# A change to a kernel

A Trainium2 kernel in raw Bass. Each change is traced through the code before it is run; then its result is given, and at the end why.

## The inputs

From the reference program:

~~~python
kernel_name = 'mk_cond_resid_d2_seqx_r8_fa2a04'
~~~

The reference program's inputs, by name, type and shape:

~~~text
x: float32 [64, 32, 256]
itok_B_1_198: int32 [64]
itok_B_0_7: int32 [64]
L0_cond_weights: float32 [200, 32, 32]
L1_cond_Wg: float32 [256, 1024]
L1_cond_Wu: float32 [256, 1024]
L1_cond_Wd: float32 [1024, 256]
L1_cond_Ag: float32 [8, 256, 16]
L1_cond_Bg: float32 [8, 16, 1024]
L1_cond_Au: float32 [8, 256, 16]
L1_cond_Bu: float32 [8, 16, 1024]
L1_cond_Ad: float32 [8, 1024, 16]
L1_cond_Bd: float32 [8, 16, 256]
~~~

## The kernel

This version passes the check below.

~~~python
from contextlib import ExitStack
import concourse.bass as bass
from concourse import mybir
from concourse.alu_op_type import AluOpType as ALU
F32 = mybir.dt.float32
F32R = mybir.dt.float32r
I32 = mybir.dt.int32
U32 = mybir.dt.uint32
ACT = mybir.ActivationFunctionType
HI, LO = 0, 1
PASSES = ((HI, HI), (HI, LO), (LO, HI))
def cond_lora_block(
    nc: bass.Bass,
    x: bass.AP,
    condition: bass.AP,
    adapter: bass.AP,
    w_cond: bass.AP,
    Wg: bass.AP,
    Wu: bass.AP,
    Wd: bass.AP,
    Ag: bass.AP,
    Bg: bass.AP,
    Au: bass.AP,
    Bu: bass.AP,
    Ad: bass.AP,
    Bd: bass.AP,
    out: bass.AP,
):
    B, C, H = x.shape
    S = w_cond.shape[0]
    I = Wg.shape[1]
    N, _, R = Ag.shape
    P = 128
    TB = P // C
    TILES = B * C // P
    GT = 4
    T = GT * P
    GROUPS = TILES // GT
    GB = GT * TB
    HK = H // P
    Q = I // P
    WCH = 4
    WC = I // WCH
    QC = Q // WCH
    NR = N * R
    assert NR == P and T == 512 and TB * C == P and H == 256
    AC = 2 * HK + Q
    D_ROWS, K_ROWS = N * Q, N * HK
    WDP = Q // 4
    tiles_of = lambda ap: ap.rearrange("b c t -> (b c) t").rearrange("(j p) t -> p j t", p=P)
    x_dram = tiles_of(x)
    out_dram = tiles_of(out)
    w_rows = w_cond.rearrange("s c d -> (s c) d")
    with ExitStack() as ctx:
        def sb(name, shape, dt):
            return ctx.enter_context(nc.sbuf_tensor(name, shape, dt))
        def sem(name):
            return ctx.enter_context(nc.semaphore(name))
        ident = sb("ident", [P, P], F32)
        eye_c = sb("eye_c", [P, C], F32)
        p_index = sb("p_index", [P, 1], F32)
        c_index = sb("c_index", [P, 1], F32)
        cond_bc = sb("cond_bc", [P, B], I32)
        adapter_bc = sb("adapter_bc", [P, B], I32)
        w_row_index = sb("w_row_index", [P, TILES], U32)
        mask_d = sb("mask_d", [P, B], F32)
        mask_ge = sb("mask_ge", [P, B], F32)
        mask = sb("mask", [P, B], F32)
        x_raw = sb("x_raw", [P, GT, H], F32)
        w_gathered = sb("w_gathered", [P, TILES, C], F32)
        mix = sb("mix", [P, GT, P], F32)
        x1 = [sb(f"x1_{s}", [P, HK, T], F32R) for s in ("hi", "lo")]
        x1_whole = sb("x1_whole", [P, HK, T], F32)
        x1_rows = sb("x1_rows", [P, GT, H], F32)
        w_raw = [sb(f"w_raw_{m}", [P, HK, I], F32) for m in ("g", "u")]
        w_gu = [[sb(f"w_{m}_{s}", [P, HK, I], F32R) for s in ("hi", "lo")] for m in ("g", "u")]
        wd = [sb(f"wd_{s}", [P, Q, H], F32R) for s in ("hi", "lo")]
        a_rows = sb("a_rows", [D_ROWS + 2 * K_ROWS, P, R], F32)
        a_t = [sb(f"a_t_{s}", [P, AC, N, R], F32R) for s in ("hi", "lo")]
        b_raw = sb("b_raw", [P, 2 * I + H], F32)
        b_all = [sb(f"b_{s}", [P, 2 * I + H], F32R) for s in ("hi", "lo")]
        z32 = sb("z32", [P, 2, T], F32)
        table_warm = sb("table_warm", [P, 1], F32)
        z = [[sb(f"z_{m}_{s}", [P, T], F32R) for s in ("hi", "lo")] for m in ("g", "u")]
        zd = [sb(f"zd_{s}", [P, T], F32R) for s in ("hi", "lo")]
        h32 = sb("h32", [P, 2, T], F32)
        h = [sb(f"h_{s}", [P, Q, T], F32R) for s in ("hi", "lo")]
        out_sb = sb("out_sb", [P, GT, H], F32)
        bank = [ctx.enter_context(nc.psum_tensor(f"bank{i}", [P, 512], F32)) for i in range(8)]
        ps_gate, ps_up, ps_out, ps_misc = bank[0:2], bank[2:4], bank[4:6], bank[6:8]
        wd_raw = w_raw[0][:, :, :].rearrange("p k n -> p (k n)").rearrange("p (q n) -> p q n", q=Q)
        cond_in = sem("cond_in")
        adapter_in = sem("adapter_in")
        x_in = sem("x_in")
        a_gu_in = sem("a_gu_in")
        a_d_in = sem("a_d_in")
        w_in = [sem(f"w_in{c}") for c in range(WCH)]
        b_in = [sem(f"b_in_{m}") for m in ("g", "u", "d")]
        wd_in = sem("wd_in")
        first_gathered = [sem(f"first_gathered{j}") for j in range(GT)]
        gathered = [sem(f"gathered{g}") for g in range(1, GROUPS)]
        consts_ready = sem("consts_ready")
        index_const_ready = sem("index_const_ready")
        ident_memset = sem("ident_memset")
        index_ready = sem("index_ready")
        eye_ready = sem("eye_ready")
        mix_zeroed = sem("mix_zeroed")
        warm_zeroed = sem("warm_zeroed")
        mask_step = sem("mask_step")
        mask_ready = sem("mask_ready")
        mix_ready = sem("mix_ready")
        a_gu_turned = sem("a_gu_turned")
        a_gu_hi_ready = sem("a_gu_hi_ready")
        a_gu_ready = sem("a_gu_ready")
        a_d_turned = sem("a_d_turned")
        a_d_hi_ready = sem("a_d_hi_ready")
        a_d_ready = sem("a_d_ready")
        w_hi_ready = sem("w_hi_ready")
        first_w_ready = sem("first_w_ready")
        w_ready = sem("w_ready")
        b_hi_ready = sem("b_hi_ready")
        b_ready = [sem(f"b_ready_{m}") for m in ("g", "u", "d")]
        wd_hi_ready = sem("wd_hi_ready")
        wd_ready = sem("wd_ready")
        mixed = sem("mixed")
        x1_hi_ready = sem("x1_hi_ready")
        x1_ready = sem("x1_ready")
        z_done = sem("z_done")
        z_masked = sem("z_masked")
        z_hi_ready = sem("z_hi_ready")
        z_ready = [sem(f"z_ready_{m}") for m in ("g", "u")]
        gate_up_done = sem("gate_up_done")
        silu_done = sem("silu_done")
        h_done = sem("h_done")
        h_hi_ready = sem("h_hi_ready")
        h_ready = sem("h_ready")
        x1_whole_ready = sem("x1_whole_ready")
        x1_rows_ready = sem("x1_rows_ready")
        zd_done = sem("zd_done")
        zd_masked = sem("zd_masked")
        zd_hi_ready = sem("zd_hi_ready")
        zd_ready = sem("zd_ready")
        out_done = sem("out_done")
        out_copied = sem("out_copied")
        out_stored = [sem(f"out_stored{b}") for b in range(2)]
        BLOCKS = (P // 32) ** 2
        block = ctx.enter_context(nc.Block())
        def group_mask(g):
            return mask[:, bass.ds(g * GB, GB)].unsqueeze(2).to_broadcast([P, GB, C])
        def by_batch(ap):
            return ap.rearrange("p (b c) -> p b c", c=C)
        def a_turned_gu(m):
            v = ps_out[0][:, :].rearrange("p (r m n c) -> p m n c r", m=2, n=N, c=HK)
            return v[:, m]
        def a_place_gu(s, m):
            return a_t[s][:, m * HK:(m + 1) * HK, :, :].rearrange("p c n r -> p n c r")
        def a_turned_d(half):
            return ps_out[1 - half][:, :].rearrange("p (r n c) -> p n c r", n=N, c=Q)
        def a_place_d(s, half):
            v = a_t[s][:, 2 * HK:, :, half * R // 2:(half + 1) * R // 2]
            return v.rearrange("p c n r -> p n c r")
        def b_lo(eng, ops, m):
            at = slice(m * I, min((m + 1) * I, 2 * I + H))
            eng.wait_ge(b_hi_ready, m + 1)
            ops.tensor_tensor(b_all[LO][:, at], b_raw[:, at], b_all[HI][:, at].bitcast(F32),
                              ALU.subtract).then_inc(b_ready[m], 1)
        def z_lo(eng, ops, g, m):
            eng.wait_ge(z_hi_ready, 2 * g + m + 1)
            ops.tensor_tensor(z[m][LO][:, :], z32[:, m, :], z[m][HI][:, :].bitcast(F32),
                              ALU.subtract).then_inc(z_ready[m], 1)
        @block.sync
        def _(sp):
            sp.dma_start(cond_bc[:, :], condition.partition_broadcast(P)).then_inc(cond_in, 16)
            sp.dma_start(x_raw[:, :, :], x_dram[:, 0:GT, :]).then_inc(x_in, 16)
            def load_a(row, A):
                n_rows = A.shape[0] * A.shape[1] // P
                sp.dma_start(a_rows[row:row + n_rows, :, :],
                             A.rearrange("n t r -> (n t) r").rearrange("(e p) r -> e p r", p=P))\
                  .then_inc(a_d_in if row == 0 else a_gu_in, 16)
            def load_w(c):
                for m, W in enumerate((Wg, Wu)):
                    sp.dma_start(w_raw[m][:, :, c * WC:(c + 1) * WC],
                                 W.rearrange("(k p) n -> p k n", p=P)[:, :, c * WC:(c + 1) * WC]
                                 ).then_inc(w_in[c], 16)
            load_a(D_ROWS, Ag)
            load_a(D_ROWS + K_ROWS, Au)
            load_w(0)
            for j in range(GT):
                sp.wait_ge(first_gathered[j], 16)
            for m, Bm in enumerate((Bg, Bu)):
                sp.dma_start(b_raw[:, m * I:(m + 1) * I],
                             Bm.rearrange("n r i -> (n r) i")).then_inc(b_in[m], 16)
            load_w(1)
            load_a(0, Ad)
            load_w(2)
            load_w(3)
            sp.dma_start(b_raw[:, 2 * I:], Bd.rearrange("n r i -> (n r) i")).then_inc(b_in[2], 16)
            def load_x(g):
                tile = g * GT
                sp.dma_start(x_raw[:, :, :], x_dram[:, bass.ds(tile, GT), :]).then_inc(x_in, 16)
            sp.wait_ge(mixed, HK)
            load_x(1)
            sp.wait_ge(first_w_ready, 2)
            sp.wait_ge(w_ready, 2 * (WCH - 1))
            sp.dma_start(wd_raw, Wd.rearrange("(q p) n -> p q n", p=P)).then_inc(wd_in, 16)
            def store(g):
                for b in range(2):
                    sp.wait_ge(out_copied, 2 * g + b + 1)
                    sp.dma_start(out_dram[:, bass.ds(g * GT + 2 * b, 2), :],
                                 out_sb[:, 2 * b:2 * b + 2, :]).then_inc(out_stored[b], 16)
            with sp.Fori(2, GROUPS) as ahead:
                store(ahead - 2)
                sp.wait_ge(mixed, HK * ahead)
                for b in range(2):
                    sp.wait_ge(out_stored[b], 16 * ahead - 16)
                load_x(ahead)
            store(GROUPS - 2)
            store(GROUPS - 1)
            for b in range(2):
                sp.wait_ge(out_stored[b], 16 * GROUPS)
        @block.gpsimd
        def _(pool):
            nc.gpsimd.iota(p_index[:, :], [[0, 1]], base=0, channel_multiplier=1,
                           allow_small_or_imprecise_dtypes=True).then_inc(index_const_ready, 1)
            for q in range(TB):
                pool.wait_ge(index_const_ready, q + 1)
                nc.gpsimd.iota(c_index[q * C:(q + 1) * C, :], [[0, 1]], base=0, channel_multiplier=1,
                               allow_small_or_imprecise_dtypes=True).then_inc(index_const_ready, 1)
            pool.wait_ge(index_const_ready, 1 + TB)
            nc.gpsimd.memset(ident[:, :], 0.0).then_inc(ident_memset, 1)
            pool.wait_ge(ident_memset, 1)
            nc.gpsimd.affine_select(out=ident[:, :], in_=ident[:, :], compare_op=ALU.not_equal, fill=1.0,
                                    base=0, pattern=[[-1, P]], channel_multiplier=1
                                    ).then_inc(consts_ready, 1)
            def gather(first, n):
                for j in range(first, first + n):
                    nc.gpsimd.indirect_dma_start(
                        w_gathered[:, j, :], None, w_rows,
                        bass.IndirectOffsetOnAxis(ap=w_row_index[:, j:j + 1], axis=0),
                    ).then_inc(first_gathered[j] if j < GT else gathered[j // GT - 1], 16)
            pool.wait_ge(index_ready, TB)
            gather(0, GT)
            def x1_sum(g):
                pool.wait_ge(x1_ready, HK * g + HK)
                nc.gpsimd.tensor_tensor(x1_whole[:, :, :], x1[HI][:, :, :].bitcast(F32),
                                        x1[LO][:, :, :].bitcast(F32), ALU.add).then_inc(x1_whole_ready, 1)
            for m in range(2):
                pool.wait_ge(w_hi_ready, m + 1)
                nc.gpsimd.tensor_tensor(w_gu[m][LO][:, :, :WC], w_raw[m][:, :, :WC],
                                        w_gu[m][HI][:, :, :WC].bitcast(F32), ALU.subtract
                                        ).then_inc(first_w_ready, 1)
            b_lo(pool, nc.gpsimd, 0)
            z_lo(pool, nc.gpsimd, 0, 0)
            gather(GT, GT)
            x1_sum(0)
            def group(g, first=False, last=False):
                for i in range(Q):
                    pool.wait_ge(h_hi_ready, Q * g + i + 1)
                    nc.gpsimd.tensor_tensor(h[LO][:, i, :], h32[:, i % 2, :], h[HI][:, i, :].bitcast(F32),
                                            ALU.subtract).then_inc(h_ready, 1)
                    if first:
                        gather(2 * GT + i, 1)
                if first:
                    b_lo(pool, nc.gpsimd, 2)
                pool.wait_ge(zd_hi_ready, g + 1)
                nc.gpsimd.tensor_tensor(zd[LO][:, :], z32[:, 0, :], zd[HI][:, :].bitcast(F32),
                                        ALU.subtract).then_inc(zd_ready, 1)
                if not last:
                    for m in range(2):
                        z_lo(pool, nc.gpsimd, g + 1, m)
                    pool.wait_ge(x1_rows_ready, BLOCKS * g + BLOCKS)
                    x1_sum(g + 1)
            group(0, first=True)
            with pool.Fori(1, GROUPS - 1) as g:
                group(g)
            group(GROUPS - 1, last=True)
        @block.scalar
        def _(act):
            act.dma_start(adapter_bc[:, :], adapter.partition_broadcast(P)).then_inc(adapter_in, 16)
            act.wait_ge(index_const_ready, 1)
            nc.scalar.activation(table_warm[:, :], p_index[:, :], ACT.Silu)
            def x1_hi(g):
                for k in range(HK):
                    act.wait_ge(mixed, HK * g + k + 1)
                    nc.scalar.copy(x1[HI][:, k, :], ps_misc[k][:, :]).then_inc(x1_hi_ready, 1)
            def z_hi(g):
                for m in range(2):
                    act.wait_ge(z_masked, 2 * g + m + 1)
                    nc.scalar.copy(z[m][HI][:, :], z32[:, m, :]).then_inc(z_hi_ready, 1)
            def w_hi(c):
                act.wait_ge(w_in[c], 32)
                for m in range(2):
                    nc.scalar.copy(w_gu[m][HI][:, :, c * WC:(c + 1) * WC],
                                   w_raw[m][:, :, c * WC:(c + 1) * WC]).then_inc(w_hi_ready, 1)
            def b_hi(m, columns):
                act.wait_ge(b_in[m], 16)
                nc.scalar.copy(b_all[HI][:, columns], b_raw[:, columns]).then_inc(b_hi_ready, 1)
            def wd_hi(c):
                at = slice(c * WDP, (c + 1) * WDP)
                act.wait_ge(wd_in, 16)
                nc.scalar.copy(wd[HI][:, at, :], wd_raw[:, at, :]).then_inc(wd_hi_ready, 1)
            w_hi(0)
            act.wait_ge(a_gu_turned, 1)
            for m in range(2):
                nc.scalar.copy(a_place_gu(HI, m), a_turned_gu(m)).then_inc(a_gu_hi_ready, 1)
            x1_hi(0)
            b_hi(0, slice(0, I))
            b_hi(1, slice(I, 2 * I))
            z_hi(0)
            w_hi(1)
            def group(g, first=False, last=False):
                for i in range(Q):
                    act.wait_ge(gate_up_done, Q * g + i + 1)
                    if i >= 2:
                        act.wait_ge(h_ready, Q * g + i - 1)
                    nc.scalar.activation(h32[:, i % 2, :], ps_gate[i % 2][:, :], ACT.Silu
                                         ).then_inc(silu_done, 1)
                    if first and i in (0, 2):
                        w_hi(2 + i // 2)
                    if first and i in (1, 3):
                        half = i // 2
                        act.wait_ge(a_d_turned, half + 1)
                        nc.scalar.copy(a_place_d(HI, half), a_turned_d(half)).then_inc(a_d_hi_ready, 1)
                    if first and i >= 4:
                        wd_hi(i - 4)
                    act.wait_ge(h_done, Q * g + i + 1)
                    nc.scalar.copy(h[HI][:, i, :], h32[:, i % 2, :]).then_inc(h_hi_ready, 1)
                if first:
                    b_hi(2, slice(2 * I, None))
                if not last:
                    x1_hi(g + 1)
                act.wait_ge(zd_masked, g + 1)
                nc.scalar.copy(zd[HI][:, :], z32[:, 0, :]).then_inc(zd_hi_ready, 1)
                if not last:
                    z_hi(g + 1)
            group(0, first=True)
            with act.Fori(1, GROUPS - 1) as g:
                group(g)
            group(GROUPS - 1, last=True)
        @block.vector
        def _(dve):
            nc.vector.memset(z[0][HI][:, :].bitcast(F32), 0.0).then_inc(warm_zeroed, 1)
            nc.vector.memset(mix[:, :, :], 0.0).then_inc(mix_zeroed, 1)
            dve.wait_ge(index_const_ready, 1 + TB)
            dve.wait_ge(cond_in, 16)
            for q in range(TB):
                at = slice(q * C, (q + 1) * C)
                nc.vector.tensor_scalar(w_row_index[at, :], cond_bc[at, q::TB], float(C), c_index[at, :],
                                        ALU.mult, ALU.add).then_inc(index_ready, 1)
            dve.wait_ge(consts_ready, 1)
            for q in range(TB):
                at = slice(q * C, (q + 1) * C)
                nc.vector.tensor_copy(eye_c[at, :], ident[at, at]).then_inc(eye_ready, 1)
            dve.wait_ge(adapter_in, 16)
            nc.vector.tensor_scalar(mask_d[:, :], adapter_bc[:, :], -float(R), p_index[:, :],
                                    ALU.mult, ALU.add).then_inc(mask_step, 1)
            dve.wait_ge(mask_step, 1)
            nc.vector.tensor_scalar(mask_ge[:, :], mask_d[:, :], 0.0, None, ALU.is_ge).then_inc(mask_step, 1)
            dve.wait_ge(mask_step, 2)
            nc.vector.scalar_tensor_tensor(mask[:, :], mask_d[:, :], R - 0.5, mask_ge[:, :],
                                           ALU.is_lt, ALU.mult).then_inc(mask_ready, 1)
            def mix_tiles(g, tiles):
                for q in range(TB):
                    at = slice(q * C, (q + 1) * C)
                    n = tiles.stop - tiles.start
                    nc.vector.tensor_tensor(mix[at, tiles, at],
                                            w_gathered[at, bass.ds(g * GT + tiles.start, n), :],
                                            eye_c[at, :].unsqueeze(1).to_broadcast([C, n, C]),
                                            ALU.add).then_inc(mix_ready, 1)
            def x1_lo(g):
                for k in range(HK):
                    dve.wait_ge(x1_hi_ready, HK * g + k + 1)
                    nc.vector.tensor_tensor(x1[LO][:, k, :], ps_misc[k][:, :], x1[HI][:, k, :].bitcast(F32),
                                            ALU.subtract).then_inc(x1_ready, 1)
            def z_mask(g):
                for m in range(2):
                    dve.wait_ge(z_done, 2 * g + m + 1)
                    if m == 0 and not (isinstance(g, int) and g == 0):
                        dve.wait_ge(zd_ready, g)
                    nc.vector.tensor_tensor(by_batch(z32[:, m, :]), by_batch(ps_misc[m][:, :]),
                                            group_mask(g), ALU.mult).then_inc(z_masked, 1)
            def w_lo(c):
                for m in range(2):
                    dve.wait_ge(w_hi_ready, 2 * c + m + 1)
                    nc.vector.tensor_tensor(w_gu[m][LO][:, :, c * WC:(c + 1) * WC],
                                            w_raw[m][:, :, c * WC:(c + 1) * WC],
                                            w_gu[m][HI][:, :, c * WC:(c + 1) * WC].bitcast(F32),
                                            ALU.subtract).then_inc(w_ready, 1)
            def wd_lo(c):
                at = slice(c * WDP, (c + 1) * WDP)
                dve.wait_ge(wd_hi_ready, c + 1)
                nc.vector.tensor_tensor(wd[LO][:, at, :], wd_raw[:, at, :], wd[HI][:, at, :].bitcast(F32),
                                        ALU.subtract).then_inc(wd_ready, 1)
            dve.wait_ge(mix_zeroed, 1)
            dve.wait_ge(eye_ready, TB)
            for j in range(GT):
                dve.wait_ge(first_gathered[j], 16)
                mix_tiles(0, slice(j, j + 1))
            dve.wait_ge(a_gu_hi_ready, 2)
            for m in range(2):
                nc.vector.tensor_tensor(a_place_gu(LO, m), a_turned_gu(m), a_place_gu(HI, m).bitcast(F32),
                                        ALU.subtract).then_inc(a_gu_ready, 1)
            x1_lo(0)
            b_lo(dve, nc.vector, 1)
            dve.wait_ge(mask_ready, 1)
            z_mask(0)
            z_lo(dve, nc.vector, 0, 1)
            w_lo(1)
            def turn_x1(n):
                a, b = n // (P // 32), n % (P // 32)
                src = x1_whole[32 * a:32 * a + 32, :, :].rearrange("p k (j b t) -> p k j b t", b=P // 32, t=32)
                dst = x1_rows[32 * b:32 * b + 32, :, :].rearrange("p j (k a t) -> p k j a t", k=HK, t=32)
                nc.vector.transpose(dst[:, :, :, a, :].bitcast(U32), src[:, :, :, b, :].bitcast(U32)
                                    ).then_inc(x1_rows_ready, 1)
            def group(g, first=False, last=False):
                for i in range(Q):
                    dve.wait_ge(silu_done, Q * g + i + 1)
                    nc.vector.tensor_tensor(h32[:, i % 2, :], h32[:, i % 2, :], ps_up[i % 2][:, :],
                                            ALU.mult).then_inc(h_done, 1)
                    if first and i in (0, 2):
                        w_lo(2 + i // 2)
                    if first and i in (1, 3):
                        half = i // 2
                        dve.wait_ge(a_d_hi_ready, half + 1)
                        nc.vector.tensor_tensor(a_place_d(LO, half), a_turned_d(half),
                                                a_place_d(HI, half).bitcast(F32),
                                                ALU.subtract).then_inc(a_d_ready, 1)
                    if first and i >= 4:
                        wd_lo(i - 4)
                    if i == 2:
                        dve.wait_ge(x1_whole_ready, g + 1)
                    if i >= 2:
                        for n in range(BLOCKS * (i - 2) // (Q - 2), BLOCKS * (i - 1) // (Q - 2)):
                            turn_x1(n)
                    if not last and i == 5:
                        dve.wait_ge(mixed, HK * g + HK)
                        if first:
                            dve.wait_ge(gathered[0], 16 * GT)
                        mix_tiles(g + 1, slice(0, GT))
                if first:
                    for later in gathered[1:]:
                        dve.wait_ge(later, 16 * GT)
                if not last:
                    x1_lo(g + 1)
                dve.wait_ge(zd_done, g + 1)
                nc.vector.tensor_tensor(by_batch(z32[:, 0, :]), by_batch(ps_gate[0][:, :]), group_mask(g),
                                        ALU.mult).then_inc(zd_masked, 1)
                if not last:
                    z_mask(g + 1)
                dve.wait_ge(x1_rows_ready, BLOCKS * g + BLOCKS)
                for b in range(2):
                    dve.wait_ge(out_done, 2 * g + b + 1)
                    if last:
                        dve.wait_ge(out_stored[b], 16 * g)
                    pair = slice(2 * b, 2 * b + 2)
                    nc.vector.tensor_tensor(out_sb[:, pair, :].rearrange("p j t -> p (j t)"), ps_out[b][:, :],
                                            x1_rows[:, pair, :].rearrange("p j t -> p (j t)"),
                                            ALU.add).then_inc(out_copied, 1)
            group(0, first=True)
            with dve.Fori(1, GROUPS - 1) as g:
                group(g)
            group(GROUPS - 1, last=True)
        @block.tensor
        def _(pe):
            def turn_a(rows, o, ranks):
                width = rows.stop - rows.start
                for e, r in enumerate(ranks):
                    last = nc.tensor.transpose(o[:, e * width:(e + 1) * width], a_rows[rows, :, r],
                                               ident[rows, rows])
                return last
            def warm_up(n):
                for _ in range(n):
                    nc.tensor.matmul(ps_gate[1][:, :], z[0][HI][:, :P], z[0][HI][:, :], start=True, stop=True,
                                     skip_group_check=True)
            pe.wait_ge(warm_zeroed, 1)
            warm_up(10)
            pe.wait_ge(consts_ready, 1)
            pe.wait_ge(a_gu_in, 32)
            turn_a(slice(D_ROWS, D_ROWS + 2 * K_ROWS), ps_out[0], range(R)).then_inc(a_gu_turned, 1)
            def turn_a_d(half):
                turn_a(slice(0, D_ROWS), ps_out[1 - half], range(half * R // 2, (half + 1) * R // 2)
                       ).then_inc(a_d_turned, 1)
            def mm(o, lhsT, rhs, start, stop):
                return nc.tensor.matmul(o, lhsT, rhs, start=start, stop=stop, skip_group_check=True)
            def x1_part(j, k):
                return mm(ps_misc[k][:, j * P:(j + 1) * P], x_raw[:, j, k * P:(k + 1) * P], mix[:, j, :],
                          j == 0, j == GT - 1)
            def mix_group(g):
                pe.wait_ge(x_in, 16 * g + 16)
                pe.wait_ge(mix_ready, GT * TB + TB * g)
                for k in range(HK):
                    for j in range(GT):
                        last = x1_part(j, k)
                    last.then_inc(mixed, 1)
            def z_gate_up(g):
                pe.wait_ge(x1_ready, HK * g + HK)
                for m in range(2):
                    for k in range(HK):
                        for n, (a, b) in enumerate(PASSES):
                            last = mm(ps_misc[m][:, :],
                                      a_t[a][:, m * HK + k, :, :].rearrange("p n r -> p (n r)"),
                                      x1[b][:, k, :], k == 0 and n == 0, k == HK - 1 and n == 2)
                    last.then_inc(z_done, 1)
            def gate_up_base(g, i):
                if i >= 2:
                    pe.wait_ge(h_done, Q * g + i - 1)
                if i >= QC:
                    pe.wait_ge(w_ready, 2 * (i // QC))
                for m, ps in enumerate((ps_gate, ps_up)):
                    for k in range(HK):
                        for n, (a, b) in enumerate(PASSES):
                            mm(ps[i % 2][:, :], w_gu[m][a][:, k, i * P:(i + 1) * P], x1[b][:, k, :],
                               k == 0 and n == 0, False)
            def gate_up_lora(g, i):
                for m, ps in enumerate((ps_gate, ps_up)):
                    if i == 0:
                        pe.wait_ge(z_ready[m], g + 1)
                        pe.wait_ge(b_ready[m], 1)
                    at = slice(m * I + i * P, m * I + (i + 1) * P)
                    for n, (a, b) in enumerate(PASSES):
                        last = mm(ps[i % 2][:, :], b_all[a][:, at], z[m][b][:, :], False, n == 2)
                last.then_inc(gate_up_done, 1)
            warm_up(8)
            pe.wait_ge(x_in, 16)
            for j in range(GT):
                pe.wait_ge(mix_ready, TB * (j + 1))
                for k in range(HK):
                    last = x1_part(j, k)
                    if j == GT - 1:
                        last.then_inc(mixed, 1)
            for b in (HI, LO):
                for k in range(HK):
                    pe.wait_ge(x1_ready if b == LO else x1_hi_ready, k + 1)
                    for m, ps in enumerate((ps_gate, ps_up)):
                        if b == HI and k == 0:
                            pe.wait_ge(first_w_ready, m + 1)
                        for a in ((HI, LO) if b == HI else (HI,)):
                            mm(ps[0][:, :], w_gu[m][a][:, k, 0:P], x1[b][:, k, :],
                               a == HI and b == HI and k == 0, False)
            pe.wait_ge(a_gu_ready, 2)
            z_gate_up(0)
            gate_up_base(0, 1)
            pe.wait_ge(a_d_in, 16)
            for half in range(2):
                turn_a_d(half)
            def group(g, first=False, last=False):
                for i in range(Q):
                    if not (first and i < 2):
                        gate_up_base(g, i)
                    gate_up_lora(g, i)
                if not last:
                    mix_group(g + 1)
                pe.wait_ge(a_d_ready, 2)
                pe.wait_ge(h_done, Q * g + Q - 1)
                for i in range(Q):
                    pe.wait_ge(h_ready, Q * g + i + 1)
                    for n, (a, b) in enumerate(PASSES):
                        done = mm(ps_gate[0][:, :],
                                  a_t[a][:, 2 * HK + i, :, :].rearrange("p n r -> p (n r)"),
                                  h[b][:, i, :], i == 0 and n == 0, i == Q - 1 and n == 2)
                done.then_inc(zd_done, 1)
                if not last:
                    z_gate_up(g + 1)
                pe.wait_ge(wd_ready, Q // WDP)
                for pair in range(GT // 2):
                    places = [(ps_out[pair][:, e * H:(e + 1) * H],
                               slice((2 * pair + e) * P, (2 * pair + e + 1) * P)) for e in range(2)]
                    for o, tok in places:
                        for i in range(Q):
                            for n, (a, b) in enumerate(PASSES):
                                mm(o, h[a][:, i, tok], wd[b][:, i, :],
                                   tok is places[0][1] and i == 0 and n == 0, False)
                    if pair == 0:
                        pe.wait_ge(zd_ready, g + 1)
                        pe.wait_ge(b_ready[2], 1)
                    for e, (o, tok) in enumerate(places):
                        for n, (a, b) in enumerate(PASSES):
                            done = mm(o, zd[a][:, tok], b_all[b][:, 2 * I:], False, e == 1 and n == 2)
                    done.then_inc(out_done, 1)
            group(0, first=True)
            with pe.Fori(1, GROUPS - 1) as g:
                group(g)
            group(GROUPS - 1, last=True)
_INS = ["x", "itok_B_1_198", "itok_B_0_7", "L0_cond_weights", "L1_cond_Wg", "L1_cond_Wu", "L1_cond_Wd",
        "L1_cond_Ag", "L1_cond_Bg", "L1_cond_Au", "L1_cond_Bu", "L1_cond_Ad", "L1_cond_Bd"]
def kernel(**inputs):
    import numpy as _np
    import concourse.bacc as _bacc
    from concourse import mybir as _mybir
    from concourse.bass_utils import run_bass_kernel_spmd as _run
    nc = _bacc.Bacc("TRN2", target_bir_lowering=False, num_devices=1)
    arrays, args = {}, []
    for name in _INS:
        a = _np.ascontiguousarray(inputs[name])
        arrays[f"in_{name}_dram"] = a
        args.append(nc.dram_tensor(f"in_{name}_dram", a.shape, _mybir.dt.from_np(a.dtype),
                                   kind="ExternalInput").ap())
    out = nc.dram_tensor("out_dram", inputs["x"].shape, _mybir.dt.float32, kind="ExternalOutput").ap()
    cond_lora_block(nc, *args, out)
    r = _run(nc, [arrays], core_ids=[0])
    return r.results[0]["out_dram"]
~~~

## The check

Each version is built for the chip and then run in the instruction-level simulator with its race detector on. The run must end, and the outputs must be finite and agree with the reference within bounds. A version can fail by a data race, a semaphore race, a deadlock, NaN or inf, wrong values, a read of memory that it has not written, or a refusal by the build. The simulator fills memory that was never written with NaN and refuses most reads of bytes that still belong to an earlier tile.

## Change 1, to the kernel above

~~~diff
--- before.py
+++ after.py
@@ -47,6 +47,8 @@
     AC = 2 * HK + Q
     D_ROWS, K_ROWS = N * Q, N * HK
     WDP = Q // 4
+    AW = TB * R
+    WAW = AW + H + AW
     tiles_of = lambda ap: ap.rearrange("b c t -> (b c) t").rearrange("(j p) t -> p j t", p=P)
     x_dram = tiles_of(x)
     out_dram = tiles_of(out)
@@ -65,6 +67,10 @@
         w_row_index = sb("w_row_index", [P, TILES], U32)
         mask_d = sb("mask_d", [P, B], F32)
         mask_ge = sb("mask_ge", [P, B], F32)
+        half_index = sb("half_index", [P, 1], F32)
+        minus_half = sb("minus_half", [P, 1], F32)
+        r_index = sb("r_index", [P, 1], F32)
+        bd_row_index = sb("bd_row_index", [P, TILES], U32)
         mask = sb("mask", [P, B], F32)
         x_raw = sb("x_raw", [P, GT, H], F32)
         w_gathered = sb("w_gathered", [P, TILES, C], F32)
@@ -72,30 +78,37 @@
         x1 = [sb(f"x1_{s}", [P, HK, T], F32R) for s in ("hi", "lo")]
         x1_whole = sb("x1_whole", [P, HK, T], F32)
         x1_rows = sb("x1_rows", [P, GT, H], F32)
-        w_raw = [sb(f"w_raw_{m}", [P, HK, I], F32) for m in ("g", "u")]
+        staged = sb("staged", [P, 2 * HK * I + 2 * I], F32)
         w_gu = [[sb(f"w_{m}_{s}", [P, HK, I], F32R) for s in ("hi", "lo")] for m in ("g", "u")]
-        wd = [sb(f"wd_{s}", [P, Q, H], F32R) for s in ("hi", "lo")]
+        wd_a = [sb(f"wd_a_{s}", [P, Q, WAW], F32R) for s in ("hi", "lo")]
         a_rows = sb("a_rows", [D_ROWS + 2 * K_ROWS, P, R], F32)
         a_t = [sb(f"a_t_{s}", [P, AC, N, R], F32R) for s in ("hi", "lo")]
-        b_raw = sb("b_raw", [P, 2 * I + H], F32)
-        b_all = [sb(f"b_{s}", [P, 2 * I + H], F32R) for s in ("hi", "lo")]
+        b_all = [sb(f"b_{s}", [P, 2 * I], F32R) for s in ("hi", "lo")]
+        bd = [sb(f"bd_{s}", [P, GT, H], F32R) for s in ("hi", "lo")]
         z32 = sb("z32", [P, 2, T], F32)
         table_warm = sb("table_warm", [P, 1], F32)
         z = [[sb(f"z_{m}_{s}", [P, T], F32R) for s in ("hi", "lo")] for m in ("g", "u")]
-        zd = [sb(f"zd_{s}", [P, T], F32R) for s in ("hi", "lo")]
+        zd_twice = sb("zd_twice", [P, TB, 2, R], F32)
+        zd_turned = sb("zd_turned", [P, P], F32)
+        zd_hi = sb("zd_hi", [P, P], F32R)
+        zd = [sb(f"zd_{e}", [P, P], F32R) for e in ("even", "odd")]
         h32 = sb("h32", [P, 2, T], F32)
         h = [sb(f"h_{s}", [P, Q, T], F32R) for s in ("hi", "lo")]
         out_sb = sb("out_sb", [P, GT, H], F32)
         bank = [ctx.enter_context(nc.psum_tensor(f"bank{i}", [P, 512], F32)) for i in range(8)]
         ps_gate, ps_up, ps_out, ps_misc = bank[0:2], bank[2:4], bank[4:6], bank[6:8]
-        wd_raw = w_raw[0][:, :, :].rearrange("p k n -> p (k n)").rearrange("p (q n) -> p q n", q=Q)
+        w_raw = [staged[:, m * HK * I:(m + 1) * HK * I].rearrange("p (k n) -> p k n", k=HK) for m in range(2)]
+        b_raw = staged[:, 2 * HK * I:]
+        wd_raw = staged[:, :HK * I].rearrange("p (q n) -> p q n", q=Q)
+        bd_raw = staged[:, HK * I:].rearrange("p (j n) -> p j n", j=TILES)
+        wd = [w[:, :, AW:AW + H] for w in wd_a]
         cond_in = sem("cond_in")
         adapter_in = sem("adapter_in")
         x_in = sem("x_in")
         a_gu_in = sem("a_gu_in")
         a_d_in = sem("a_d_in")
         w_in = [sem(f"w_in{c}") for c in range(WCH)]
-        b_in = [sem(f"b_in_{m}") for m in ("g", "u", "d")]
+        b_in = [sem(f"b_in_{m}") for m in ("g", "u")]
         wd_in = sem("wd_in")
         first_gathered = [sem(f"first_gathered{j}") for j in range(GT)]
         gathered = [sem(f"gathered{g}") for g in range(1, GROUPS)]
@@ -119,7 +132,14 @@
         first_w_ready = sem("first_w_ready")
         w_ready = sem("w_ready")
         b_hi_ready = sem("b_hi_ready")
-        b_ready = [sem(f"b_ready_{m}") for m in ("g", "u", "d")]
+        b_ready = [sem(f"b_ready_{m}") for m in ("g", "u")]
+        r_index_step = sem("r_index_step")
+        bd_index_ready = sem("bd_index_ready")
+        bd_gathered = [sem(f"bd_gathered{g}") for g in range(GROUPS)]
+        bd_hi_ready = sem("bd_hi_ready")
+        bd_ready = sem("bd_ready")
+        a_hi_gathered = sem("a_hi_gathered")
+        a_lo_gathered = sem("a_lo_gathered")
         wd_hi_ready = sem("wd_hi_ready")
         wd_ready = sem("wd_ready")
         mixed = sem("mixed")
@@ -136,9 +156,9 @@
         h_ready = sem("h_ready")
         x1_whole_ready = sem("x1_whole_ready")
         x1_rows_ready = sem("x1_rows_ready")
-        zd_done = sem("zd_done")
-        zd_masked = sem("zd_masked")
-        zd_hi_ready = sem("zd_hi_ready")
+        down_done = sem("down_done")
+        zd_zeroed = sem("zd_zeroed")
+        zd_step = sem("zd_step")
         zd_ready = sem("zd_ready")
         out_done = sem("out_done")
         out_copied = sem("out_copied")
@@ -160,7 +180,7 @@
             v = a_t[s][:, 2 * HK:, :, half * R // 2:(half + 1) * R // 2]
             return v.rearrange("p c n r -> p n c r")
         def b_lo(eng, ops, m):
-            at = slice(m * I, min((m + 1) * I, 2 * I + H))
+            at = slice(m * I, (m + 1) * I)
             eng.wait_ge(b_hi_ready, m + 1)
             ops.tensor_tensor(b_all[LO][:, at], b_raw[:, at], b_all[HI][:, at].bitcast(F32),
                               ALU.subtract).then_inc(b_ready[m], 1)
@@ -168,6 +188,16 @@
             eng.wait_ge(z_hi_ready, 2 * g + m + 1)
             ops.tensor_tensor(z[m][LO][:, :], z32[:, m, :], z[m][HI][:, :].bitcast(F32),
                               ALU.subtract).then_inc(z_ready[m], 1)
+        def out_place(j):
+            b = (ps_gate[1], ps_up[1], ps_out[0], ps_out[1])[j]
+            at = AW if j % 2 == 0 else 0
+            return b, b[:, at:at + H], b[:, 0:AW] if j % 2 == 0 else b[:, H:H + AW]
+        def adapters_a(eng, copy, s, done, g, j):
+            for q in range(TB):
+                n = eng.value_load(adapter_bc[0:1, bass.ds(g * GB + j * TB + q, 1)], min_val=0, max_val=N - 1)
+                at = (0 if j % 2 == 0 else AW + H) + q * R
+                copy(wd_a[s][:, :, at:at + R], a_t[s][:, 2 * HK:, bass.ds(n, 1), :].rearrange("p c n r -> p c (n r)")
+                     ).then_inc(done, 1)
         @block.sync
         def _(sp):
             sp.dma_start(cond_bc[:, :], condition.partition_broadcast(P)).then_inc(cond_in, 16)
@@ -194,7 +224,6 @@
             load_a(0, Ad)
             load_w(2)
             load_w(3)
-            sp.dma_start(b_raw[:, 2 * I:], Bd.rearrange("n r i -> (n r) i")).then_inc(b_in[2], 16)
             def load_x(g):
                 tile = g * GT
                 sp.dma_start(x_raw[:, :, :], x_dram[:, bass.ds(tile, GT), :]).then_inc(x_in, 16)
@@ -205,7 +234,7 @@
             sp.dma_start(wd_raw, Wd.rearrange("(q p) n -> p q n", p=P)).then_inc(wd_in, 16)
             def store(g):
                 for b in range(2):
-                    sp.wait_ge(out_copied, 2 * g + b + 1)
+                    sp.wait_ge(out_copied, GT * g + 2 * b + 2)
                     sp.dma_start(out_dram[:, bass.ds(g * GT + 2 * b, 2), :],
                                  out_sb[:, 2 * b:2 * b + 2, :]).then_inc(out_stored[b], 16)
             with sp.Fori(2, GROUPS) as ahead:
@@ -244,27 +273,47 @@
                 pool.wait_ge(x1_ready, HK * g + HK)
                 nc.gpsimd.tensor_tensor(x1_whole[:, :, :], x1[HI][:, :, :].bitcast(F32),
                                         x1[LO][:, :, :].bitcast(F32), ALU.add).then_inc(x1_whole_ready, 1)
+            def gather_bd(j):
+                nc.gpsimd.indirect_dma_start(
+                    bd_raw[:, j, :], None, Bd.rearrange("n r i -> (n r) i"),
+                    bass.IndirectOffsetOnAxis(ap=bd_row_index[:, j:j + 1], axis=0),
+                ).then_inc(bd_gathered[j // GT], 16)
             for m in range(2):
                 pool.wait_ge(w_hi_ready, m + 1)
                 nc.gpsimd.tensor_tensor(w_gu[m][LO][:, :, :WC], w_raw[m][:, :, :WC],
                                         w_gu[m][HI][:, :, :WC].bitcast(F32), ALU.subtract
                                         ).then_inc(first_w_ready, 1)
+            gather(GT, 3)
             b_lo(pool, nc.gpsimd, 0)
             z_lo(pool, nc.gpsimd, 0, 0)
-            gather(GT, GT)
+            gather(GT + 3, 2)
             x1_sum(0)
+            pool.wait_ge(bd_index_ready, TB)
+            pool.wait_ge(b_ready[1], 1)
             def group(g, first=False, last=False):
                 for i in range(Q):
                     pool.wait_ge(h_hi_ready, Q * g + i + 1)
                     nc.gpsimd.tensor_tensor(h[LO][:, i, :], h32[:, i % 2, :], h[HI][:, i, :].bitcast(F32),
                                             ALU.subtract).then_inc(h_ready, 1)
-                    if first:
-                        gather(2 * GT + i, 1)
+                    if first and i < 4:
+                        gather(2 * GT + 1 + 2 * i, min(2, TILES - (2 * GT + 1 + 2 * i)))
+                    if first and i == 4:
+                        pool.wait_ge(w_ready, 2 * (WCH - 1))
+                    if first and i >= 4:
+                        gather_bd(i - 4)
+                        gather_bd(i)
+                    if i == 5:
+                        pool.wait_ge(a_d_ready, 2)
+                        if not first:
+                            pool.wait_ge(down_done, GT * g)
+                    if i in (5, 6):
+                        adapters_a(pool, nc.gpsimd.tensor_copy, LO, a_lo_gathered, g, i - 5)
+                for j in (2, 3):
+                    pool.wait_ge(down_done, GT * g + j - 1)
+                    adapters_a(pool, nc.gpsimd.tensor_copy, LO, a_lo_gathered, g, j)
                 if first:
-                    b_lo(pool, nc.gpsimd, 2)
-                pool.wait_ge(zd_hi_ready, g + 1)
-                nc.gpsimd.tensor_tensor(zd[LO][:, :], z32[:, 0, :], zd[HI][:, :].bitcast(F32),
-                                        ALU.subtract).then_inc(zd_ready, 1)
+                    for j in range(TILES // 2, TILES):
+                        gather_bd(j)
                 if not last:
                     for m in range(2):
                         z_lo(pool, nc.gpsimd, g + 1, m)
@@ -323,16 +372,29 @@
                         nc.scalar.copy(a_place_d(HI, half), a_turned_d(half)).then_inc(a_d_hi_ready, 1)
                     if first and i >= 4:
                         wd_hi(i - 4)
+                    if i == 5:
+                        act.wait_ge(a_d_hi_ready, 2)
+                        if not first:
+                            act.wait_ge(down_done, GT * g)
+                    if i in (5, 6):
+                        adapters_a(act, nc.scalar.copy, HI, a_hi_gathered, g, i - 5)
                     act.wait_ge(h_done, Q * g + i + 1)
                     nc.scalar.copy(h[HI][:, i, :], h32[:, i % 2, :]).then_inc(h_hi_ready, 1)
-                if first:
-                    b_hi(2, slice(2 * I, None))
                 if not last:
                     x1_hi(g + 1)
-                act.wait_ge(zd_masked, g + 1)
-                nc.scalar.copy(zd[HI][:, :], z32[:, 0, :]).then_inc(zd_hi_ready, 1)
+                if first:
+                    act.wait_ge(bd_gathered[0], 16 * GT)
+                else:
+                    act.wait_ge(out_done, GT * g)
+                nc.scalar.copy(bd[HI][:, :, :], bd_raw[:, bass.ds(g * GT, GT), :]).then_inc(bd_hi_ready, 1)
+                for j in (2, 3):
+                    act.wait_ge(down_done, GT * g + j - 1)
+                    adapters_a(act, nc.scalar.copy, HI, a_hi_gathered, g, j)
                 if not last:
                     z_hi(g + 1)
+                if first:
+                    for later in bd_gathered[1:]:
+                        act.wait_ge(later, 16 * GT)
             group(0, first=True)
             with act.Fori(1, GROUPS - 1) as g:
                 group(g)
@@ -341,6 +403,7 @@
         def _(dve):
             nc.vector.memset(z[0][HI][:, :].bitcast(F32), 0.0).then_inc(warm_zeroed, 1)
             nc.vector.memset(mix[:, :, :], 0.0).then_inc(mix_zeroed, 1)
+            nc.vector.memset(zd_turned[:, :], 0.0).then_inc(zd_zeroed, 1)
             dve.wait_ge(index_const_ready, 1 + TB)
             dve.wait_ge(cond_in, 16)
             for q in range(TB):
@@ -359,6 +422,18 @@
             dve.wait_ge(mask_step, 2)
             nc.vector.scalar_tensor_tensor(mask[:, :], mask_d[:, :], R - 0.5, mask_ge[:, :],
                                            ALU.is_lt, ALU.mult).then_inc(mask_ready, 1)
+            nc.vector.tensor_scalar(half_index[:, :], c_index[:, :], R - 0.5, None, ALU.is_gt
+                                    ).then_inc(r_index_step, 1)
+            dve.wait_ge(r_index_step, 1)
+            nc.vector.tensor_scalar(minus_half[:, :], half_index[:, :], -1.0, None, ALU.mult
+                                    ).then_inc(r_index_step, 1)
+            nc.vector.scalar_tensor_tensor(r_index[:, :], half_index[:, :], -float(R), c_index[:, :],
+                                           ALU.mult, ALU.add).then_inc(r_index_step, 1)
+            dve.wait_ge(r_index_step, 3)
+            for q in range(TB):
+                at = slice(q * C, (q + 1) * C)
+                nc.vector.tensor_scalar(bd_row_index[at, :], adapter_bc[at, q::TB], float(R), r_index[at, :],
+                                        ALU.mult, ALU.add).then_inc(bd_index_ready, 1)
             def mix_tiles(g, tiles):
                 for q in range(TB):
                     at = slice(q * C, (q + 1) * C)
@@ -375,8 +450,6 @@
             def z_mask(g):
                 for m in range(2):
                     dve.wait_ge(z_done, 2 * g + m + 1)
-                    if m == 0 and not (isinstance(g, int) and g == 0):
-                        dve.wait_ge(zd_ready, g)
                     nc.vector.tensor_tensor(by_batch(z32[:, m, :]), by_batch(ps_misc[m][:, :]),
                                             group_mask(g), ALU.mult).then_inc(z_masked, 1)
             def w_lo(c):
@@ -412,6 +485,29 @@
                 dst = x1_rows[32 * b:32 * b + 32, :, :].rearrange("p j (k a t) -> p k j a t", k=HK, t=32)
                 nc.vector.transpose(dst[:, :, :, a, :].bitcast(U32), src[:, :, :, b, :].bitcast(U32)
                                     ).then_inc(x1_rows_ready, 1)
+            def zd_parts(g, j):
+                steps = (TB + 2) * (GT * g + j)
+                dve.wait_ge(down_done, GT * g + j + 1)
+                nc.vector.tensor_copy(zd_twice[:, :, :, :],
+                                      out_place(j)[2].rearrange("p (q r) -> p q r", q=TB).unsqueeze(2)
+                                      .to_broadcast([P, TB, 2, R])).then_inc(zd_step, 1)
+                dve.wait_ge(zd_step, steps + 1)
+                for q in range(TB):
+                    at = slice(q * C, (q + 1) * C)
+                    nc.vector.transpose(zd_turned[at, at].bitcast(U32),
+                                        zd_twice[at, q, :, :].rearrange("p h r -> p (h r)").bitcast(U32)
+                                        ).then_inc(zd_step, 1)
+                dve.wait_ge(zd_step, steps + 1 + TB)
+                nc.vector.tensor_copy(zd_hi[:, :], zd_turned[:, :]).then_inc(zd_step, 1)
+                dve.wait_ge(zd_step, steps + 2 + TB)
+                nc.vector.scalar_tensor_tensor(zd[j % 2][:, :], zd_hi[:, :].bitcast(F32), minus_half[:, :],
+                                               zd_turned[:, :], ALU.mult, ALU.add).then_inc(zd_ready, 1)
+            def copy_out(g, j, last):
+                dve.wait_ge(out_done, GT * g + j + 1)
+                if last and j % 2 == 0:
+                    dve.wait_ge(out_stored[j // 2], 16 * g)
+                nc.vector.tensor_tensor(out_sb[:, j, :], out_place(j)[1], x1_rows[:, j, :],
+                                        ALU.add).then_inc(out_copied, 1)
             def group(g, first=False, last=False):
                 for i in range(Q):
                     dve.wait_ge(silu_done, Q * g + i + 1)
@@ -442,20 +538,17 @@
                         dve.wait_ge(later, 16 * GT)
                 if not last:
                     x1_lo(g + 1)
-                dve.wait_ge(zd_done, g + 1)
-                nc.vector.tensor_tensor(by_batch(z32[:, 0, :]), by_batch(ps_gate[0][:, :]), group_mask(g),
-                                        ALU.mult).then_inc(zd_masked, 1)
+                dve.wait_ge(bd_hi_ready, g + 1)
+                nc.vector.tensor_tensor(bd[LO][:, :, :], bd_raw[:, bass.ds(g * GT, GT), :],
+                                        bd[HI][:, :, :].bitcast(F32), ALU.subtract).then_inc(bd_ready, 1)
+                dve.wait_ge(x1_rows_ready, BLOCKS * g + BLOCKS)
+                for j in range(GT):
+                    zd_parts(g, j)
+                    if j >= 1:
+                        copy_out(g, j - 1, last)
                 if not last:
                     z_mask(g + 1)
-                dve.wait_ge(x1_rows_ready, BLOCKS * g + BLOCKS)
-                for b in range(2):
-                    dve.wait_ge(out_done, 2 * g + b + 1)
-                    if last:
-                        dve.wait_ge(out_stored[b], 16 * g)
-                    pair = slice(2 * b, 2 * b + 2)
-                    nc.vector.tensor_tensor(out_sb[:, pair, :].rearrange("p j t -> p (j t)"), ps_out[b][:, :],
-                                            x1_rows[:, pair, :].rearrange("p j t -> p (j t)"),
-                                            ALU.add).then_inc(out_copied, 1)
+                copy_out(g, GT - 1, last)
             group(0, first=True)
             with dve.Fori(1, GROUPS - 1) as g:
                 group(g)
@@ -545,38 +638,44 @@
                 turn_a_d(half)
             def group(g, first=False, last=False):
                 for i in range(Q):
+                    if i == 1 and not first:
+                        pe.wait_ge(out_copied, GT * g - 2)
                     if not (first and i < 2):
                         gate_up_base(g, i)
                     gate_up_lora(g, i)
                 if not last:
                     mix_group(g + 1)
-                pe.wait_ge(a_d_ready, 2)
-                pe.wait_ge(h_done, Q * g + Q - 1)
-                for i in range(Q):
-                    pe.wait_ge(h_ready, Q * g + i + 1)
-                    for n, (a, b) in enumerate(PASSES):
-                        done = mm(ps_gate[0][:, :],
-                                  a_t[a][:, 2 * HK + i, :, :].rearrange("p n r -> p (n r)"),
-                                  h[b][:, i, :], i == 0 and n == 0, i == Q - 1 and n == 2)
-                done.then_inc(zd_done, 1)
+                pe.wait_ge(h_done, Q * g + Q)
+                if first:
+                    pe.wait_ge(wd_ready, Q // WDP)
+                else:
+                    pe.wait_ge(out_copied, GT * g)
+                def down(j):
+                    b = out_place(j)[0][:, 0:H + AW]
+                    beside = slice(0, AW + H) if j % 2 == 0 else slice(AW, WAW)
+                    pe.wait_ge(a_hi_gathered, TB * GT * g + TB * (j + 1))
+                    pe.wait_ge(a_lo_gathered, TB * GT * g + TB * (j + 1))
+                    for i in range(Q):
+                        if j == 0:
+                            pe.wait_ge(h_ready, Q * g + i + 1)
+                        for n, (a, c) in enumerate(PASSES):
+                            done = mm(b, h[a][:, i, j * P:(j + 1) * P], wd_a[c][:, i, beside],
+                                      i == 0 and n == 0, False)
+                    done.then_inc(down_done, 1)
+                def down_lora(j):
+                    if j == 0:
+                        pe.wait_ge(bd_ready, g + 1)
+                    pe.wait_ge(zd_ready, GT * g + j + 1)
+                    for s in (HI, LO):
+                        done = mm(out_place(j)[1], zd[j % 2][:, :], bd[s][:, j, :], False, s == LO)
+                    done.then_inc(out_done, 1)
+                for j in range(GT):
+                    down(j)
+                    if j >= 1:
+                        down_lora(j - 1)
                 if not last:
                     z_gate_up(g + 1)
-                pe.wait_ge(wd_ready, Q // WDP)
-                for pair in range(GT // 2):
-                    places = [(ps_out[pair][:, e * H:(e + 1) * H],
-                               slice((2 * pair + e) * P, (2 * pair + e + 1) * P)) for e in range(2)]
-                    for o, tok in places:
-                        for i in range(Q):
-                            for n, (a, b) in enumerate(PASSES):
-                                mm(o, h[a][:, i, tok], wd[b][:, i, :],
-                                   tok is places[0][1] and i == 0 and n == 0, False)
-                    if pair == 0:
-                        pe.wait_ge(zd_ready, g + 1)
-                        pe.wait_ge(b_ready[2], 1)
-                    for e, (o, tok) in enumerate(places):
-                        for n, (a, b) in enumerate(PASSES):
-                            done = mm(o, zd[a][:, tok], b_all[b][:, 2 * I:], False, e == 1 and n == 2)
-                    done.then_inc(out_done, 1)
+                down_lora(GT - 1)
             group(0, first=True)
             with pe.Fori(1, GROUPS - 1) as g:
                 group(g)
~~~

### Trace

1. Hunks in order.
- `AW`, `WAW`, new index tensors.
- `staged` replaces `w_raw`/`b_raw`; `wd_a` replaces `wd`; `b_all` shrinks; new `bd`, `zd_twice`, `zd_turned`, `zd_hi`, `zd` even/odd; views over `staged`.
- Semaphores: `bd_*`, `a_hi_gathered`, `a_lo_gathered`, `down_done`, `zd_step`, `zd_zeroed`.
- Helpers `out_place`, `adapters_a`.
- SP: Bd load removed, store threshold per tile.
- Pool: gathers regrouped, `gather_bd`, LO adapter copies.
- ACT: HI adapter copies, `bd[HI]`.
- DVE: memset, row indices, `zd_parts`, `copy_out`, `bd[LO]`.
- PE: `down(j)`, `down_lora(j)`, new waits.

2. Sizes. The A views need R*N*4 = 512 and R/2*N*Q = 512, so Q=8, I=1024. The rows N*(Q+4) must fit 128, and the block transposes fit R=16, N=8, C=32, TB=4. The old `gather(2 * GT + i, 1)` over 8 trips gives TILES=16, GROUPS=4. AW=64, WAW=384.

3. Does SBUF fit? Bytes per partition: small constants and masks 2068; x_raw 4096; w_gathered 2048; mix 2048; x1 8192; x1_whole 4096; x1_rows 4096; staged 24576; w_gu 32768; wd_a 24576; a_rows 8192; a_t 12288; b_all 16384; bd 8192; z32 4096; table_warm 4; z 8192; zd group 2560; h32 4096; h 32768; out_sb 4096. Sum 209432. The Trainium skill, on SBUF size, leaves 224 minus 16 KiB, which is 212992. About 3.5 KB remains; rounding six one-word tensors up to 32 bytes adds under 200.

4. Views of `staged` (6144 words): w_raw[0] 0..2048, w_raw[1] 2048..4096, b_raw 4096..6144, wd_raw 0..2048, bd_raw 2048..6144 = 16*256. Bd tiles 0..7 lie on w_raw[1], tiles 8..15 on b_raw.

5. Can a Bd gather overwrite live w_raw[1]? Tiles (0,4),(1,5),(2,6),(3,7) go at i=4..7 after `pool.wait_ge(w_ready, 2 * (WCH - 1))`, so chunks 1..3 are read. Chunk 0 was read by Pool itself, whose issue order is no completion proof; but PE waited `first_w_ready` for both before `gate_up_done`, and Pool has since waited `h_hi_ready`. Ordered. Tiles 8..15 follow `b_ready[1]`; `b_ready[0]` is waited by PE before the first `gate_up_done`. Also ordered.

6. Gather counts: 4..6, then 7..8, then i=0: 9,10; 11,12; 13,14; i=3: min(2,1)=1, tile 15. Each `gathered` gets 4*16=64. `bd_gathered[0]` gets tiles 0..3, 64; the others get theirs after the trips. ACT waits for the later ones after `z_hi(1)`, and Pool issues them before its `z_lo`, so no cycle appears.

7. Indices: half_index is c>15.5, r_index = c-16*half. Waits of 1 and 3 match three increments. bd_row_index = adapter*16 + r; the column stride `q::TB` gives batch 4j+q. Start partitions of data and pointer scalar agree. Pool waits `bd_index_ready` 4.

8. Is adapter_bc landed for `value_load`? ACT has no wait on `adapter_in`. DVE waits it before the masks, and ACT waits `z_masked` in `z_hi(0)`; Pool has `bd_index_ready`. Values 0..7 fit max N-1.

9. `adapters_a` at i=5,6: even tile columns 0..64, odd 320..384; wd_hi/wd_lo write 64..320, disjoint. HI source: `a_d_hi_ready` 2; LO source: `a_d_ready` 2. Reuse: j=0,1 of g wait `down_done` 4g; j=2 waits 4g+1 (even slot), j=3 waits 4g+2 (odd slot). PE waits 16g+4(j+1) on both counters, four increments per tile. For g=1, j=0: 20. Matches.

10. `down(j)`: even uses [A|Wd], output 64..320, zd 0..64; odd uses [Wd|A], output 0..256, zd 256..320. 320 words fit one bank. `start` only on i=0,n=0; the LoRA pass adds to columns whose bits are set.

11. Bank reuse. Tiles use banks 1, 3, 4, 5. `h_done` 8g+8 covers the final reads of banks 1 and 3. Bank 4/5 A transposes: the removed direct `a_d_ready` wait is reached through `a_lo_gathered`. In g+1, i=1 waits 4(g+1)-2 copies, covering tiles 0 and 1; all four are waited before the downs. DVE reads zd of bank j while PE works another bank; `down_lora(j)` waits `zd_ready`. No shared bank in flight.

12. `zd_parts`: 1+4+1 = 6 `zd_step` increments, and `steps` = 6(4g+j); waits +1, +5, +6. g=0,j=1: 7, 11, 12. g=3,j=3: base 90. Transposes are 32x32, token block q against A of batch q. Row 16h+r: h=0 gives zd rounded to F32R, h=1 gives zd minus zd_hi. bd has the same row twice, with HI and LO passes; all products appear.

13. zd even/odd reuse: `zd_parts(2)` follows `copy_out(0)`, which waited `out_done` 1, the last read of even. `zd_parts(3)` follows `copy_out(1)`. Next group's j=0 follows copy 2. Closed.

14. Does DVE overwrite zd_turned while the previous combine reads it? The transposes of j+1 follow a wait on the `zd_step` of a copy queued behind that combine; VectorE is a strict FIFO per the Trainium skill, and the pipe is drained between ops. The wait is not on the combine's own semaphore.

15. `zd_zeroed` is never waited. The memset feeds reads in `zd_parts` far later on DVE. Between them DVE waits `eye_ready` and `r_index_step` from its own later instructions, so in-order completion puts the memset earlier. This rests on FIFO completion, the softest point with step 14.

16. bd: HI rewrite waits `out_done` 4g; LO waits `bd_hi_ready`. PE waits `bd_ready` once per group. z_mask loses its `zd_ready` wait, but z32 no longer holds zd; earlier z32 readers precede `gate_up_done` through `z_ready`.

17. Cycle hunt. PE: d0,d1,L0,d2,L1,d3,L2,z,L3. DVE: z0,z1,c0,z2,c1,z3,c2,zmask,c3. ACT: x1_hi, bd HI, then after d0 and d1. d2 needs only d0 done; z needs x1_lo, placed before z0. No ring.

18. Stores: pair b waits 4g+2b+2. out_sb in group 1 is written after `mix_group(2)`, which needs load_x(2), issued after store(0) finished; the last group waits `out_stored` 48 at j=0 and 2. Good.

19. Weighing. No step gives a fault. The riskiest new access is the unwaited zd_turned memset, closed by later DVE increments that DVE itself waits, such as `dve.wait_ge(r_index_step, 3)`; next is the space margin. A pass is forecast.

Verdict before the run: it passes the check (chance of passing: 80 in 100).

### Result

The version passed the check.

## Why change 1 passed

A near version deadlocked:

~~~text
DeadlockException: Deadlock detected!
simulate(): machine quiescent with 19 timeline(s) still parked — deadlock:
  core 0 I-1556: parked on SemWait { wait: SyncWait { sync_type: semaphore, id: 143, ant_name: Some("bd_gathered0"), wait_mode: sem_ge_imm, wait_value: Some(64), wait_reg: None }, receive_overhead_ns: 8 }
  core 0 I-2668: parked on SemWait { wait: SyncWait { sync_type: semaphore, id: 154, ant_name: Some("x1_hi_ready"), wait_mode: sem_ge_imm, wait_value: Some(3), wait_reg: None }, receive_overhead_ns: 7 }
[cut]
~~~

From that version to this one:

~~~diff
--- before.py
+++ after.py
@@ -379,14 +379,13 @@
                     if i in (5, 6):
                         adapters_a(act, nc.scalar.copy, HI, a_hi_gathered, g, i - 5)
-                    if i == 7:
-                        act.wait_ge(bd_gathered[0], 16 * GT)
-                        if not first:
-                            act.wait_ge(out_done, GT * g)
-                        nc.scalar.copy(bd[HI][:, :, :], bd_raw[:, bass.ds(g * GT, GT), :]
-                                       ).then_inc(bd_hi_ready, 1)
                     act.wait_ge(h_done, Q * g + i + 1)
                     nc.scalar.copy(h[HI][:, i, :], h32[:, i % 2, :]).then_inc(h_hi_ready, 1)
                 if not last:
                     x1_hi(g + 1)
+                if first:
+                    act.wait_ge(bd_gathered[0], 16 * GT)
+                else:
+                    act.wait_ge(out_done, GT * g)
+                nc.scalar.copy(bd[HI][:, :, :], bd_raw[:, bass.ds(g * GT, GT), :]).then_inc(bd_hi_ready, 1)
                 for j in (2, 3):
                     act.wait_ge(down_done, GT * g + j - 1)
~~~

The near version broke where ACT waits for the gathered Bd tiles. Pool fills `bd_gathered[0]` with `gather_bd(i - 4)` at i = 4..7, so the fourth 16, reaching 64, comes from tile 3 at i = 7. Pool reaches that only after `pool.wait_ge(h_hi_ready, Q * g + i + 1)`, which is 8 in group 0.

ACT makes the eighth `h_hi_ready` increment with its copy into `h[HI]` at i = 7. The near version waited for `bd_gathered[0]` at 64 ahead of that copy. ACT therefore needed tile 3, and Pool needed ACT's copy.

The printed part of the message shows one end of the ring: an instruction is parked on `bd_gathered0` at 64, and ACT's is the only wait on that semaphore in the code. Pool's wait on `h_hi_ready` is not in the printed lines and follows from the code. Another is parked on `x1_hi_ready` at 3, which is `x1_lo(1)` on DVE starved by the stopped ACT.

This version waits after the trip loop and after `x1_hi(g + 1)`, when all eight `h_hi_ready` increments are issued and owe nothing to Bd. `x1_hi(1)` needs `mixed`, which comes from `mix_group(1)` and does not depend on Bd either. The rule comes from the code: an in-order engine must issue the increment its partner needs to make the awaited one before waiting on that partner.

The trace in hindsight. The forecast was right. Step 17 decided the deadlock question, with "No ring", but it followed PE, DVE and the `down_done` chain. It never set `bd_gathered[0]` against `h_hi_ready`, the pair that hung the near version, though steps 5 and 6 had the trips and counts for it.

Step 6 is false in "the others get theirs after the trips": `gather_bd(i)` issues tiles 4..7 at i = 4..7, so `bd_gathered[1]` also gets its 64 within the trips. Only tiles 8..15 come after them, for the last two semaphores.

The pass settles for the checker the unwaited `zd_zeroed` of step 15, the `zd_turned` reuse of step 14 and the space margin of step 3. It settles none of the ordering on a chip.

To carry over. When a wait for a gather is added to one engine and the gathers are issued inside another engine's loop, find the trip that issues the last one. Check that the waiting engine has already issued every increment that trip waits for.
